# A change to a kernel

A Trainium2 kernel in raw Bass. Each change is traced through the code before it is run; then its result is given, and at the end why.

## The inputs

The reference program's inputs, by name, type and shape:

~~~text
x: float32 [8, 256, 1024]
ctx_4096: float32 [8, 256, 1024]
L0_xattn_Wq: float32 [1024, 1024]
L0_xattn_bq: float32 [1024]
L0_xattn_Wk: float32 [1024, 1024]
L0_xattn_bk: float32 [1024]
L0_ffn_qweight: int32 [128, 1024]
L0_ffn_qzeros: int32 [8, 128]
L0_ffn_scales: float32 [8, 1024]
L0_ffn_bias: float32 [1024]
L0_ffn_g_idx: int32 [1024]
~~~

## The kernel

This version passes the check below. Parts that the changes do not touch are left out, as marked.

~~~python
from contextlib import ExitStack
import concourse.bass as bass
from concourse import mybir
ALU = mybir.AluOpType
ACT = mybir.ActivationFunctionType
AX_X = mybir.AxisListType.X
F32 = mybir.dt.float32
F32R = mybir.dt.float32r
BF16 = mybir.dt.bfloat16
I32 = mybir.dt.int32
P = 128
HALF = 512
EPS = 1e-5
NIB = 4
MASK = (1 << NIB) - 1
QUADRANTS = (0, 32, 64)
def wait(eng, sem, events):
    if not (isinstance(events, int) and events <= 0):
        eng.wait_ge(sem, events)
class Count:
    def __init__(self, sem, start=0):
        self.sem, self.start = sem, start
    def wait(self, eng, events):
        if isinstance(events, int) and events <= 0:
            return
        eng.wait_ge(self.sem, events + self.start)
class Order:
    def __init__(self, eng, sem):
        self.eng, self.sem, self.base, self.k = eng, sem, 0, 0
    def link(self, ins):
        ins.then_inc(self.sem, 1)
        self.k += 1
        self.eng.wait_ge(self.sem, self.base + self.k)
# ... lines 34 to 36 left out
    def enter(self, turn, per_turn):
        self.start, self.per_turn = self.base + self.k, per_turn
        self.base, self.k = self.start + turn * per_turn, 0
    def leave(self, turns):
        assert self.k == self.per_turn, (self.k, self.per_turn)
        self.base, self.k = self.start + turns * self.per_turn, 0
def xattn_ffn_kernel(nc, x, ctx, Wq, bq, Wk, bk, qweight, qzeros, scales, bias, g_idx, out):
    B, S, D = x.shape
    G = scales.shape[0]
    assert ctx.shape == x.shape and S == 2 * P and D == 2 * HALF and bq.shape[0] == D
    NB = D // P
    QT = S // P
    PACK = 32 // NIB
    assert NB == PACK == 8 and qweight.shape[0] == P
    SCALE = 1.0 / float(D) ** 0.5
    TILES = B * QT
    x_rows = x.rearrange("b (t p) d -> b p t d", p=P)
    ctx_rows = ctx.rearrange("b (t p) d -> b p t d", p=P)
    out_tiles = out.rearrange("b (t p) d -> (b t) p d", p=P)
    wq_rows = Wq.rearrange("(p c) i -> p c i", c=NB)
    wk_rows = Wk.rearrange("(p c) j -> p c j", c=NB)
    x1_dram = nc.dram_tensor("x1_scratch", [B * QT, P, D], F32).ap()
    x1_batches = x1_dram.rearrange("(b t) p d -> b p t d", t=QT)
    with ExitStack() as stack:
        def sb(name, shape, dt):
            return stack.enter_context(nc.sbuf_tensor(name, shape, dt))
        def sem(name):
            return stack.enter_context(nc.semaphore(name))
        started = []
        def count(name, start):
            started.append(Count(sem(name), start))
            return started[-1]
        proj_hi = sb("proj_hi", [P, NB, D], F32R)
        proj_lo = sb("proj_lo", [P, NB, D], F32R)
        DW = D + 2
        SEG = DW // 3
        shared = sb("shared", [P, 2 * NB * DW], F32R)
        def part(n, blocks):
            return shared[:, n * 2 * D:(n + 1) * 2 * D].rearrange("p (a n) -> p a n", a=blocks)
        def flat(v):
            return v.rearrange("p a n -> p (a n)")
# ... lines 78 to 85 left out
        wf = sb("wf", [P, NB, D], F32)
        xin = sb("xin", [P, QT, D], F32)
        cin = sb("cin", [P, QT, D], F32)
        xres = sb("xres", [P, QT, D], F32)
# ... lines 90 to 93 left out
        pT_hi = wq_pt[:, 0:QT * S].rearrange("p (k q) -> p k q", k=QT)
        pT_lo = wq_pt[:, D:D + QT * S].rearrange("p (k q) -> p k q", k=QT)
        wrow = sb("wrow", [P, D], F32)
# ... lines 97 to 100 left out
        KT = QUADRANTS[-1] + G
# ... lines 102 to 116 left out
        pairs = sb("pairs", [P, 11, 2], F32)
        rstd, power, ccur, rmax, nmax, ebias, esum, rsum, ones2 = (pairs[:, i, :] for i in range(9))
        cdot = pairs[:, 9:11, :]
        bank = [stack.enter_context(nc.psum_tensor(f"bank{i}", [P, HALF], F32)) for i in range(8)]
# ... lines 121 to 130 left out
        s_g, s_w = sem("gathered"), count("weights_half_made", 1)
        s_u, s_wr, s_wrow, s_cons = sem("u_summed"), sem("wrow_summed"), sem("wrow_copied"), sem("u_beta_done")
        s_x0, s_xl, s_stat, s_rstd, s_xn = sem("first_x_loaded"), sem("x_loaded"), sem("ln_stats"), sem("ln_rstd"), sem("xn_done")
        s_xtr, s_xhi, s_xlo = sem("xn_transposed"), sem("xT_hi_done"), sem("xT_lo_done")
        s_cl, s_ctr, s_chi, s_clo = sem("ctx_loaded"), sem("ctx_transposed"), sem("cT_hi_done"), sem("cT_lo_done")
        s_t, s_thi, s_tlo = sem("t_step"), sem("tT_hi_done"), sem("tT_lo_done")
        s_sc, s_eb, s_e = sem("scored"), sem("exp_bias"), sem("exp_done")
        s_ptr, s_phi, s_plo = sem("prob_transposed"), sem("pT_hi_done"), sem("pT_lo_done")
        s_cnhi, s_cnlo = sem("cn_hi_done"), sem("cn_lo_done")
        s_pv, s_x1, s_xrl, s_x1st = count("pv_summed", 1), count("x1_done", 1), sem("xres_loaded"), count("x1_stored", 1)
        s_dot = sem("row_terms")
        s_whi, s_wlo = [[sem(f"w_{n}_done{i}") for i in range(2)] for n in ("hi", "lo")]
        s_yl = [sem(f"x1_loaded{i}") for i in range(4)]
        s_bias = sem("bias_loaded")
        s_ystat, s_yrstd, s_yn, s_yb = sem("y_stats"), sem("y_rstd"), sem("yn_done"), sem("x1_plus_bias")
        s_ytr, s_yhi, s_ylo = sem("yn_transposed"), sem("yT_hi_done"), count("yT_lo_done", 1)
        s_ff, s_o = count("ffn_summed", 1), count("out_done", 4)
        s_st = [count(f"out_stored{i}", 1) for i in range(4)]
        s_dve, s_act, s_pool = sem("vector_order"), sem("scalar_order"), sem("gpsimd_order")
        s_pass = sem("wait_passed")
        wk_stage = [cin[:, 0, :], cin[:, 1, :], xin[:, 0, :], xin[:, 1, :]]
        wq_stage = [xres[:, i, :].rearrange("p (c i) -> p c i", c=NB) for i in range(2)]
        y_slot = [xin[:, 0, :], xin[:, 1, :], cin[:, 0, :], cin[:, 1, :]]
        yn_slot = [wrow[:, :], xres[:, 0, :]]
        bias_rows = xres[:, 1, :]
        y_bank = [[bank[5], bank[6]], [bank[7], bank[4]]]
        def pv_bank(g, last):
            return bank[((7, 3, 2, 4) if last else (7, 6, 0, 1))[g]]
        gid_i = wf[0:KT, 4, :].bitcast(I32)
        gid_f = wf[0:KT, 3, :]
        sc_f = wf[0:KT, 5, :]
        qz = wf[0:G, 2, 0:P].bitcast(I32)
        qz_n = wf[0:G, 6, :].bitcast(I32)
        LOOP_M = NB // 2 - 1
        UNROLL = 4
        LOOP_F = TILES // UNROLL - 1
        block = stack.enter_context(nc.Block())
        NU = NB // 2
# ... lines 169 to 172 left out
        def _(sp):
            for c in started:
                sp.sem_inc(c.sem, c.start)
            def load_wq(b, slot):
                sp.dma_start(wq_stage[slot], wq_rows[:, :, bass.ds(b * P, P)]).then_inc(s_wql[slot], 16)
            load_wq(0, 0)
            for c in range(NB):
                if c == 0:
                    for r, row in enumerate((bq, bk)):
                        sp.dma_start(bcols[:, r, :], row.rearrange("(p c) -> p c", c=NB)).then_inc(s_small, 16)
                if c >= 4:
                    sp.wait_ge(s_wklo, c - 3)
                sp.dma_start(wk_stage[c % 4], wk_rows[:, c, :]).then_inc(s_wkl[c % 4], 16)
                if c == 5:
                    load_wq(1, 1)
            sp.wait_ge(s_const, 6)
            for q in QUADRANTS:
                sp.dma_start(gid_i[q:q + G, :], g_idx.rearrange("(o n) -> o n", o=1).broadcast_to([G, D])
# ... lines 191 to 204 left out
            def batch(b, last=False):
                s_x1st.wait(sp, 16 * (b - 1))
                sp.dma_start(xres[:, :, :], x_rows[b - 1]).then_inc(s_xrl, 16)
                sp.wait_ge(s_xtr, NU * (b + 1))
                sp.wait_ge(s_dot, b + 1)
                if last:
                    for t in range(2):
                        sp.dma_start(y_slot[t], x1_dram[t]).then_inc(s_yl[t], 16)
                else:
                    sp.dma_start(xin[:, :, :], x_rows[b + 1]).then_inc(s_xl, 16)
                s_x1.wait(sp, 4 * b)
                sp.dma_start(x1_batches[b - 1], xres[:, :, :]).then_inc(s_x1st.sem, 16)
                if not last:
                    load_ctx(b + 1)
            def load_ctx(b):
                sp.wait_ge(s_cnlo, 4 * b)
                sp.wait_ge(s_ctr, NU * b)
                sp.dma_start(cin[:, :, :], ctx_rows[b]).then_inc(s_cl, 16)
            load_ctx(1)
            sp.wait_ge(s_wqlo, 2 * NB)
            with sp.Fori(1, B - 1) as b:
                batch(b)
            batch(B - 1, last=True)
            sp.wait_ge(s_cnlo, 4 * B)
            sp.wait_ge(s_ctr, NU * B)
            sp.dma_start(y_slot[2], x1_dram[2]).then_inc(s_yl[2], 16)
            s_x1st.wait(sp, 16 * (B - 1))
            sp.dma_start(xres[:, :, :], x_rows[B - 1]).then_inc(s_xrl, 16)
            s_x1.wait(sp, 4 * B)
            sp.dma_start(x1_batches[B - 1], xres[:, :, :]).then_inc(s_x1st.sem, 16)
            s_x1st.wait(sp, 16 * B)
            sp.dma_start(bias_rows, bias.rearrange("(o n) -> o n", o=1).broadcast_to([P, D])).then_inc(s_bias, 16)
            def tile(k, j, ahead):
                if ahead:
                    s = (j + 3) % UNROLL
                    s_st[s].wait(sp, 16 * k if j == 0 else 16 * (k + 1))
                    sp.dma_start(y_slot[s], x1_dram[UNROLL * k + j + 3]).then_inc(s_yl[s], 16)
                s_o.wait(sp, 2 * (UNROLL * k + j) + 2)
                sp.dma_start(out_tiles[UNROLL * k + j], y_slot[j]).then_inc(s_st[j].sem, 16)
            with sp.Fori(0, LOOP_F) as k:
                for j in range(UNROLL):
                    tile(k, j, True)
            for j in range(UNROLL):
                tile(LOOP_F, j, j == 0)
            for j in range(UNROLL):
                s_st[j].wait(sp, 16 * (LOOP_F + 1))
        @block.gpsimd
        def _(pool):
            order = Order(pool, s_pool)
            order.link(pool.memset(ident[:, :], 0.0))
            pool.affine_select(out=ident[:, :], in_=ident[:, :], compare_op=ALU.not_equal, fill=1.0,
                               base=0, pattern=[[-1, P]], channel_multiplier=1).then_inc(s_const, 1)
            pool.memset(power[:, :], -0.5).then_inc(s_const, 1)
            pool.memset(bhl_wide[:, 2 * NB:].bitcast(F32), 0.0).then_inc(s_const, 1)
            pool.memset(ones2[:, :], 1.0).then_inc(s_const, 1)
            pool.memset(gid_i, 0).then_inc(s_const, 1)
            pool.memset(sc_f, 0.0).then_inc(s_const, 1)
            pool.memset(zz[:, :], 0.0).then_inc(s_const, 1)
            order.link(pool.memset(pidi[:, :], 0))
            for q in QUADRANTS:
                order.link(pool.iota(pidi[q:q + G, :], [[0, 1]], base=0, channel_multiplier=1))
            pool.sem_inc(s_const, 1)
            def rsqrt(n, stat, var, done, made):
                pool.wait_ge(stat, n)
                pool.tensor_tensor(made, var, power[:, 0:made.shape[1]], ALU.pow).then_inc(done, 1)
            pool.wait_ge(s_tab[1], 16 * len(QUADRANTS))
            order.link(pool.tensor_tensor(sc_f, sc_f, sc_f, ALU.add))
            order.link(pool.tensor_copy(s3[:, :], sc_f))
            for lo, hi in ((32, 64), (64, KT), (64, KT)):
                order.link(pool.tensor_tensor(sc_f[lo:hi, :], sc_f[lo:hi, :], s3[lo:hi, :], ALU.subtract))
                order.link(pool.tensor_copy(s3[lo:hi, :], sc_f[lo:hi, :]))
            pool.sem_inc(s_tbl, 1)
            pool.wait_ge(s_const, 7)
            rsqrt(1, s_stat, mv[:, :, 1], s_rstd, rstd[:, :])
            rsqrt(2, s_stat, mv[:, :, 1], s_rstd, rstd[:, :])
            def tile_rsqrt(t):
                rsqrt(t + 1, s_ystat, mv[:, 0, 1:2], s_yrstd, rstd[:, 0:1])
            def ctx_lo(b):
                for h in range(2 * QT):
                    kt, cols = h // 2, slice(h % 2 * HALF, (h % 2 + 1) * HALF)
                    pool.wait_ge(s_cnhi, QT * b + kt + 1)
                    pool.tensor_tensor(cn_lo[:, kt, cols], cin[:, kt, cols], cn_hi[:, kt, cols].bitcast(F32),
                                       ALU.subtract).then_inc(s_cnlo, 1)
            ctx_lo(0)
            with pool.Fori(1, B - 1) as b:
                rsqrt(b + 2, s_stat, mv[:, :, 1], s_rstd, rstd[:, :])
                ctx_lo(b)
            tile_rsqrt(0)
            ctx_lo(B - 1)
            for t in range(NB // 2, NB):
                pool.wait_ge(s_whi[1], t - 3)
                pool.tensor_tensor(proj_lo[:, t, :], wf[:, t, :], proj_hi[:, t, :].bitcast(F32),
                                   ALU.subtract).then_inc(s_wlo[1], 1)
            def add_bias(t, j):
                pool.wait_ge(s_yn, t + 1)
                pool.tensor_tensor(y_slot[j], y_slot[j], bias_rows, ALU.add).then_inc(s_yb, 1)
            tile_rsqrt(1)
            pool.wait_ge(s_bias, 16)
            def tile(k, j, ahead=True):
                add_bias(UNROLL * k + j, j)
                if ahead:
                    tile_rsqrt(UNROLL * k + j + 2)
            with pool.Fori(0, LOOP_F) as k:
                for j in range(UNROLL):
                    tile(k, j)
            for j in range(UNROLL):
                tile(LOOP_F, j, j < 2)
        @block.scalar
        def _(act):
            def copy(out_, in_):
                return act.activation(out_, in_, ACT.Copy)
# ... lines 316 to 347 left out
            def x_hi(b, u):
                act.wait_ge(s_xtr, NU * b + u + 1)
                wait(act, s_t, NB * (b - 1) + 2 * u + 2)
                copy(flat(xT_hi[:, blocks(u), :]), bank[5][:, :]).then_inc(s_xhi, 1)
# ... lines 352 to 367 left out
            def p_hi(b):
                act.wait_ge(s_ptr, b + 1)
                s_pv.wait(act, 4 * b)
                copy(pT_hi.rearrange("p k q -> p (k q)"), bank[4][:, :]).then_inc(s_phi, 1)
            def exps(b):
                act.wait_ge(s_eb, b + 1)
                wait(act, s_ptr, b)
                s_x1.wait(act, 4 * b)
                for q in range(QT):
                    act.activation(prob[:, q, :], bank[4][:, q * S:(q + 1) * S], ACT.Exp, bias=ebias[:, q:q + 1],
                                   scale=SCALE, accum_out=esum[:, q:q + 1]).then_inc(s_e, 1)
            def w_hi(t):
                s_w.wait(act, 2 * t + 2)
                copy(proj_hi[:, t, :], wf[:, t, :]).then_inc(s_whi[t // 4], 1)
            def batch(b, first=False, last=False):
                for i in range(NB):
                    if first:
                        first_after(i)
                    elif i == 1:
                        x_hi(b, NU - 1)
                        p_hi(b - 1)
                    if i in c_unit_after:
                        c_hi(b, c_unit_after[i])
                act.wait_ge(s_t, NB * b + NB)
                if first:
                    act.wait_ge(s_cons, 2)
                for j in range(NB):
                    act.activation(tT_hi[:, j, :], bank[j // 2][:, j % 2 * S:(j % 2 + 1) * S], ACT.Identity,
                                   bias=ucol[:, j:j + 1]).then_inc(s_thi, 1)
                if not last:
                    x_hi(b + 1, 0)
                else:
                    for t in range(NB // 2, NB):
                        w_hi(t)
                s_pv.wait(act, 4 * b)
                act.wait_ge(s_cl, 16 * (b + 1))
                for kt in range(QT):
                    copy(cn_hi[:, kt, :], cin[:, kt, :]).then_inc(s_cnhi, 1)
                if not last:
                    x_hi(b + 1, 1)
                exps(b)
                if not last:
                    x_hi(b + 1, 2)
            batch(0, first=True)
            with act.Fori(1, B - 1) as b:
                batch(b)
            batch(B - 1, last=True)
            def y_hi(t, par):
                for h in range(2):
                    act.wait_ge(s_ytr, 2 * t + h + 1)
                    s_ff.wait(act, 2 * (t - 1))
                    copy(yT_hi[par][:, h * HALF:(h + 1) * HALF], y_bank[par][h][:, :]).then_inc(s_yhi, 1)
            w_hi(0)
            y_hi(0, 0)
            p_hi(B - 1)
            for t in range(1, NB // 2):
                w_hi(t)
            with act.Fori(0, LOOP_F) as k:
                for j in range(UNROLL):
                    y_hi(UNROLL * k + j + 1, (j + 1) % 2)
            for j in range(UNROLL - 1):
                y_hi(UNROLL * LOOP_F + j + 1, (j + 1) % 2)
        @block.vector
        def _(dve):
            order = Order(dve, s_dve)
            def low(out_, full, hi, done):
                return dve.tensor_tensor(out_, full, hi.bitcast(F32), ALU.subtract).then_inc(done, 1)
# ... lines 435 to 528 left out
            def x_lo(b, u):
                dve.wait_ge(s_xhi, NU * b + u + 1)
                low(flat(xT_lo[:, blocks(u), :]), bank[5][:, :], flat(xT_hi[:, blocks(u), :]), s_xlo)
# ... lines 532 to 534 left out
            def p_lo(b):
                dve.wait_ge(s_phi, b + 1)
                low(pT_lo.rearrange("p k q -> p (k q)"), bank[4][:, :], pT_hi.rearrange("p k q -> p (k q)"), s_plo)
# ... lines 538 to 545 left out
            def current_terms(b):
                wait(dve, s_eb, b)
                order.link(dve.scalar_tensor_tensor(out=ccur[:, :], in0=cdot[:, 0, :], scalar=bsum[:, 1:2],
                                                    in1=cdot[:, 1, :], op0=ALU.add, op1=ALU.add))
# ... lines 550 to 561 left out
            def softmax_bias(b):
                dve.wait_ge(s_sc, b + 1)
                order.link(dve.tensor_reduce(rmax[:, :], bank[4][:, :].rearrange("p (q s) -> p q s", q=QT), AX_X, ALU.max))
                order.link(dve.tensor_tensor(nmax[:, :], rmax[:, :], ccur[:, :], ALU.add))
                order.link(dve.tensor_scalar(nmax[:, :], nmax[:, :], -SCALE, None, ALU.mult))
                dve.scalar_tensor_tensor(out=ebias[:, :], in0=ccur[:, :], scalar=SCALE, in1=nmax[:, :],
                                         op0=ALU.mult, op1=ALU.add).then_inc(s_eb, 1)
            def residual(b, g, last=False):
                if g == 0:
                    dve.wait_ge(s_e, QT * (b + 1))
                    order.link(dve.reciprocal(rsum[:, :], esum[:, :]))
                    dve.wait_ge(s_xrl, 16 * (b + 1))
                q, cols = g // 2, slice(g % 2 * HALF, (g % 2 + 1) * HALF)
                s_pv.wait(dve, 4 * b + g + 1)
                dve.scalar_tensor_tensor(out=xres[:, q, cols], in0=pv_bank(g, last)[:, :], scalar=rsum[:, q:q + 1],
                                         in1=xres[:, q, cols], op0=ALU.mult, op1=ALU.add).then_inc(s_x1.sem, 1)
            def y_stats(t, j, turn):
                dve.wait_ge(s_yl[j], 16 * (turn + 1))
                for h in range(2):
                    ins = dve.bn_stats(stats[:, 0, h, :], y_slot[j][:, h * HALF:(h + 1) * HALF])
                order.link_apart(ins, s_pass)
                order.link(dve.bn_aggr(mv[:, 0, :], stats[:, 0, :, :].rearrange("p h s -> p (h s)")))
                dve.tensor_scalar(mv[:, 0, 1:2], mv[:, 0, 1:2], EPS, None, ALU.add).then_inc(s_ystat, 1)
            def y_apply(t, j):
                dve.wait_ge(s_yrstd, t + 1)
                wait(dve, s_ytr, 2 * (t - 1))
                dve.tensor_scalar(yn_slot[j % 2].rearrange("p (t q) -> p q t", t=PACK),
                                  y_slot[j].rearrange("p (q t) -> p q t", t=PACK), mv[:, 0, 0:1], rstd[:, 0:1],
                                  ALU.subtract, ALU.mult).then_inc(s_yn, 1)
            def batch(b, first=False, last=False):
                for i in range(NB):
                    if first:
                        first_after(i)
                    elif i == 0:
                        row_terms(b)
                    elif i == 1:
                        x_lo(b, NU - 1)
                        p_lo(b - 1)
                    if i == 1:
                        current_terms(b)
                    if i in c_unit_after:
                        c_lo(b, c_unit_after[i])
                    if i == 3:
                        pick(b)
                    if i in (4, 6):
                        weights(b, (i - 4) // 2)
                    if i == 3 and not (first or last):
                        x_loaded(b + 1)
                        ln_sums(b + 1, 0)
                    if i == 4 and not first:
                        if last:
                            y_stats(0, 0, 0)
                        else:
                            ln_moments(ln_sums(b + 1, 1))
                    if i == 5 and not first:
                        if last:
                            y_apply(0, 0)
                        else:
                            ln_apply(b + 1)
                for j in range(NB):
                    dve.wait_ge(s_thi, NB * b + 2 * (j // 2) + 2)
                    dve.scalar_tensor_tensor(out=tT_lo[:, j, :], in0=bank[j // 2][:, j % 2 * S:(j % 2 + 1) * S],
                                             scalar=ucol[:, j:j + 1], in1=tT_hi[:, j, :].bitcast(F32),
                                             op0=ALU.add, op1=ALU.subtract).then_inc(s_tlo, 1)
                    if not first and j in (3, 5, 7):
                        residual(b - 1, (j - 3) // 2)
                if not first:
                    residual(b - 1, 3)
                if not last:
                    x_lo(b + 1, 0)
                    x_lo(b + 1, 1)
                softmax_bias(b)
                if not last:
                    x_lo(b + 1, 2)
            batch(0, first=True)
            with dve.Fori(1, B - 1) as b:
                order.enter(b - 1, 15)
# ... lines 639 to 641 left out
            def w_lo(t):
                dve.wait_ge(s_whi[0], t + 1)
                low(proj_lo[:, t, :], wf[:, t, :], proj_hi[:, t, :], s_wlo[0])
            def y_lo(t, par):
                for h in range(2):
                    dve.wait_ge(s_yhi, 2 * t + h + 1)
                    cols = slice(h * HALF, (h + 1) * HALF)
                    low(yT_lo[par][:, cols], y_bank[par][h][:, :], yT_hi[par][:, cols], s_ylo.sem)
            w_lo(0)
            y_lo(0, 0)
            p_lo(B - 1)
            for t in range(1, NB // 2):
                w_lo(t)
            for g in range(4):
                residual(B - 1, g, last=True)
            y_stats(1, 1, 0)
            s_x1st.wait(dve, 16 * B)
            y_apply(1, 1)
            def tile(k, j, ahead=2):
                t = UNROLL * k + j
                if ahead >= 1:
                    y_lo(t + 1, (j + 1) % 2)
                if ahead >= 2:
                    y_stats(t + 2, (j + 2) % UNROLL, k + (j + 2) // UNROLL)
                    y_apply(t + 2, (j + 2) % UNROLL)
                dve.wait_ge(s_yb, t + 1)
                for h in range(2):
                    s_ff.wait(dve, 2 * t + h + 1)
                    cols = slice(h * HALF, (h + 1) * HALF)
                    dve.tensor_tensor(y_slot[j][:, cols], bank[2 * (j % 2) + h][:, :], y_slot[j][:, cols],
                                      ALU.add).then_inc(s_o.sem, 1)
            with dve.Fori(0, LOOP_F) as k:
                order.enter(k, 2 * UNROLL)
                for j in range(UNROLL):
                    tile(k, j)
            order.leave(LOOP_F)
            for j in range(UNROLL):
                tile(LOOP_F, j, ahead=min(2, UNROLL - 1 - j))
        @block.tensor
        def _(pe):
            def three(out_, a_hi, a_lo, b_hi, b_lo, start, stop):
                pe.matmul(out_, a_hi, b_hi, start=start, stop=False, skip_group_check=True)
                pe.matmul(out_, a_hi, b_lo, start=False, stop=False, skip_group_check=True)
                return pe.matmul(out_, a_lo, b_hi, start=False, stop=stop, skip_group_check=True)
            def gather(t, h):
                cols = slice(h * HALF, (h + 1) * HALF)
                if isinstance(t, int) and t == 0 and h == 0:
                    pe.wait_ge(s_tbl, 2)
                    pe.wait_ge(s_wrow, 2)
                if h == 0:
                    pe.wait_ge(s_oh, t + 1)
                    wait(pe, s_plo, t)
                    s_x1.wait(pe, 4 * (t - 1))
                s_w.wait(pe, 2 * t + h)
                pe.matmul(bank[4][:, :], onehot[:, :], zz[:, cols], start=True, stop=True)
                pe.matmul(bank[7][:, :], onehot[:, :], s3[:, cols], start=True, stop=True).then_inc(s_g, 1)
# ... lines 698 to 738 left out
            def x_tr(b, u):
                src = x_first if isinstance(b, int) and b == 0 else xin
                if u == 0:
                    pe.wait_ge(s_xn, QT * (b + 1))
                    if isinstance(b, int) and b == 0:
                        s_mlo.wait(pe, 3 * NB)
                wait(pe, s_xlo, NU * b + u)
                for i in range(2):
                    for t in range(QT):
                        o, f = i * S + t * P, (2 * u + i) * P
                        ins = pe.transpose(bank[5][:, o:o + P], src[:, t, f:f + P], ident[:, :])
                ins.then_inc(s_xtr, 1)
            def c_tr(b, u):
                if u == 0:
                    pe.wait_ge(s_cl, 16 * (b + 1))
                    s_x1.wait(pe, 4 * (b - 1))
                    pe.wait_ge(s_cons, 3)
                wait(pe, s_clo, NU * b + u)
                for i in range(2):
                    for t in range(QT):
                        o, f = i * S + t * P, (2 * u + i) * P
                        ins = pe.transpose(bank[6][:, o:o + P], cin[:, t, f:f + P], ident[:, :])
                ins.then_inc(s_ctr, 1)
            def p_tr(b):
                pe.wait_ge(s_e, QT * (b + 1))
                for kt in range(QT):
                    for q in range(QT):
                        o = kt * S + q * P
                        ins = pe.transpose(bank[4][:, o:o + P], prob[:, q, kt * P:(kt + 1) * P], ident[:, :])
                ins.then_inc(s_ptr, 1)
            def pv(b, last=False):
                pe.wait_ge(s_plo, b + 1)
                pe.wait_ge(s_cnlo, 4 * (b + 1))
                s_w.wait(pe, 2 * NB if last else 2 * b + 4)
                for g in range(4):
                    q, cols = g // 2, slice(g % 2 * HALF, (g % 2 + 1) * HALF)
                    if g == 1 and not last:
                        pe.wait_ge(s_clo, NU * (b + 2))
                    if g >= 2 and not last:
                        pe.wait_ge(s_tlo, NB * (b + 1) + 2 * (g - 1))
                    for kt in range(QT):
                        ins = three(pv_bank(g, last)[:, :], pT_hi[:, kt, q * P:(q + 1) * P], pT_lo[:, kt, q * P:(q + 1) * P],
                                    cn_hi[:, kt, cols], cn_lo[:, kt, cols], kt == 0, kt == QT - 1)
                    ins.then_inc(s_pv.sem, 1)
            def scores(b, last):
                pe.wait_ge(s_clo, NU * (b + 1))
                s_w.wait(pe, 2 * b + 2)
                for j in range(NB):
                    pe.wait_ge(s_tlo, NB * b + j + 1)
                    for q in range(QT):
                        qs = slice(q * P, (q + 1) * P)
                        ins = three(bank[4][:, q * S:(q + 1) * S], tT_hi[:, j, qs], tT_lo[:, j, qs],
                                    cT_hi[:, j, :], cT_lo[:, j, :], j == 0 and q == 0, j == NB - 1)
                    if j == NB // 2 and not last:
                        x_tr(b + 1, 1)
                ins.then_inc(s_sc, 1)
# ... lines 795 to 806 left out
            def batch(b, first=False, last=False):
                wait(pe, s_tlo, NB * b)
                s_x1.wait(pe, 4 * (b - 1))
                for i in range(NB):
                    pe.wait_ge(s_xlo, NU * b + i // 2 + 1)
                    for j in range(NB):
                        js = slice(j * P, (j + 1) * P)
                        ins = three(bank[j // 2][:, j % 2 * S:(j % 2 + 1) * S], proj_hi[:, i, js], proj_lo[:, i, js],
                                    xT_hi[:, i, :], xT_lo[:, i, :], i == 0 and j % 2 == 0, i == NB - 1)
                    ins.then_inc(s_t, 1)
                    if first:
                        first_after(i)
                    elif i == 1:
                        x_tr(b, NU - 1)
                        p_tr(b - 1)
                    if i in c_unit_after:
                        c_tr(b, c_unit_after[i])
                    if i in (4, 6):
                        gather(b, (i - 4) // 2)
                if not last:
                    x_tr(b + 1, 0)
                if not first:
                    pv(b - 1)
                scores(b, last)
                if not last:
                    x_tr(b + 1, 2)
            batch(0, first=True)
            with pe.Fori(1, B - 1) as b:
                batch(b)
            batch(B - 1, last=True)
            def y_tr(t, par):
                pe.wait_ge(s_yn, t + 1)
                s_ylo.wait(pe, 2 * (t - 1))
                for h in range(2):
                    for n in range(4):
                        ins = pe.transpose(y_bank[par][h][:, n * P:(n + 1) * P],
                                           yn_slot[par][:, (4 * h + n) * P:(4 * h + n + 1) * P], ident[:, :])
                    ins.then_inc(s_ytr, 1)
            s_x1.wait(pe, 4 * (B - 1))
            y_tr(0, 0)
            p_tr(B - 1)
            pv(B - 1, last=True)
            def ffn(k, j, ahead=True):
                t, par = UNROLL * k + j, j % 2
                for h in range(2):
                    cols = slice(h * HALF, (h + 1) * HALF)
                    s_o.wait(pe, 2 * (t - 2) + h + 1)
                    for n in range(NB):
                        if h == 0 and n % 4 == 0:
                            s_ylo.wait(pe, 2 * t + n // 4 + 1)
                        if h == 0 and j == 0:
                            pe.wait_ge(s_wlo[n // 4], n % 4 + 1)
                        ns = slice(n * P, (n + 1) * P)
                        ins = three(bank[2 * par + h][:, :], yT_hi[par][:, ns], yT_lo[par][:, ns],
                                    proj_hi[:, n, cols], proj_lo[:, n, cols], n == 0, n == NB - 1)
                    ins.then_inc(s_ff.sem, 1)
                    if h == 0 and ahead:
                        if j == 0 and not isinstance(k, int):
                            s_x1.wait(pe, 4 * B)
                        y_tr(t + 1, 1 - par)
            with pe.Fori(0, LOOP_F) as k:
                for j in range(UNROLL):
                    ffn(k, j)
            for j in range(UNROLL):
                ffn(LOOP_F, j, j < UNROLL - 1)
_INS = ['x', 'ctx_4096', 'L0_xattn_Wq', 'L0_xattn_bq', 'L0_xattn_Wk', 'L0_xattn_bk', 'L0_ffn_qweight',
        'L0_ffn_qzeros', 'L0_ffn_scales', 'L0_ffn_bias', 'L0_ffn_g_idx']
def kernel(**inputs):
    import numpy as np
    import concourse.bacc as bacc
    from concourse.bass_utils import run_bass_kernel_spmd
    nc = bacc.Bacc("TRN2", target_bir_lowering=False, num_devices=1)
    arrays, args = {}, []
    for name in _INS:
        a = np.ascontiguousarray(inputs[name])
        arrays[f"in_{name}"] = a
        args.append(nc.dram_tensor(f"in_{name}", a.shape, mybir.dt.from_np(a.dtype), kind="ExternalInput").ap())
    out = nc.dram_tensor("out", arrays["in_x"].shape, F32, kind="ExternalOutput").ap()
    xattn_ffn_kernel(nc, *args, out)
    return run_bass_kernel_spmd(nc, [arrays], core_ids=[0]).results[0]["out"]
~~~

## The check

Each version is built for the chip and then run in the instruction-level simulator with its race detector on. The run must end, and the outputs must be finite and agree with the reference within bounds. A version can fail by a data race, a semaphore race, a deadlock, NaN or inf, wrong values, a read of memory that it has not written, or a refusal by the build. The simulator fills memory that was never written with NaN and refuses most reads of bytes that still belong to an earlier tile.

## Change 1, to the kernel above

~~~diff
--- before.py
+++ after.py
@@ -134,7 +134,7 @@
         s_xtr, s_xhi, s_xlo = sem("xn_transposed"), sem("xT_hi_done"), sem("xT_lo_done")
         s_cl, s_ctr, s_chi, s_clo = sem("ctx_loaded"), sem("ctx_transposed"), sem("cT_hi_done"), sem("cT_lo_done")
         s_t, s_thi, s_tlo = sem("t_step"), sem("tT_hi_done"), sem("tT_lo_done")
-        s_sc, s_eb, s_e = sem("scored"), sem("exp_bias"), sem("exp_done")
+        s_sc, s_eb, s_e, s_rs = sem("scored"), sem("exp_bias"), sem("exp_done"), sem("sum_inverted")
         s_ptr, s_phi, s_plo = sem("prob_transposed"), sem("pT_hi_done"), sem("pT_lo_done")
         s_cnhi, s_cnlo = sem("cn_hi_done"), sem("cn_lo_done")
         s_pv, s_x1, s_xrl, s_x1st = count("pv_summed", 1), count("x1_done", 1), sem("xres_loaded"), count("x1_stored", 1)
@@ -151,11 +151,11 @@
         wk_stage = [cin[:, 0, :], cin[:, 1, :], xin[:, 0, :], xin[:, 1, :]]
         wq_stage = [xres[:, i, :].rearrange("p (c i) -> p c i", c=NB) for i in range(2)]
         y_slot = [xin[:, 0, :], xin[:, 1, :], cin[:, 0, :], cin[:, 1, :]]
-        yn_slot = [wrow[:, :], xres[:, 0, :]]
-        bias_rows = xres[:, 1, :]
+        yn_slot = [wrow[:, :], wf[:, NB // 2, :]]
+        bias_rows = wf[:, NB // 2 + 1, :]
         y_bank = [[bank[5], bank[6]], [bank[7], bank[4]]]
-        def pv_bank(g, last):
-            return bank[((7, 3, 2, 4) if last else (7, 6, 0, 1))[g]]
+        def pv_bank(g, kind):
+            return bank[{"": (7, 6, 0, 1), "last but one": (0, 1, 2, 3), "last": (2, 3, 5, 6)}[kind][g]]
         gid_i = wf[0:KT, 4, :].bitcast(I32)
         gid_f = wf[0:KT, 3, :]
         sc_f = wf[0:KT, 5, :]
@@ -175,16 +175,15 @@
                 sp.sem_inc(c.sem, c.start)
             def load_wq(b, slot):
                 sp.dma_start(wq_stage[slot], wq_rows[:, :, bass.ds(b * P, P)]).then_inc(s_wql[slot], 16)
-            load_wq(0, 0)
             for c in range(NB):
-                if c == 0:
+                if c == 1:
+                    load_wq(0, 0)
                     for r, row in enumerate((bq, bk)):
                         sp.dma_start(bcols[:, r, :], row.rearrange("(p c) -> p c", c=NB)).then_inc(s_small, 16)
                 if c >= 4:
                     sp.wait_ge(s_wklo, c - 3)
                 sp.dma_start(wk_stage[c % 4], wk_rows[:, c, :]).then_inc(s_wkl[c % 4], 16)
-                if c == 5:
-                    load_wq(1, 1)
+            load_wq(1, 1)
             sp.wait_ge(s_const, 6)
             for q in QUADRANTS:
                 sp.dma_start(gid_i[q:q + G, :], g_idx.rearrange("(o n) -> o n", o=1).broadcast_to([G, D])
@@ -210,12 +209,11 @@
                 if last:
                     for t in range(2):
                         sp.dma_start(y_slot[t], x1_dram[t]).then_inc(s_yl[t], 16)
-                else:
-                    sp.dma_start(xin[:, :, :], x_rows[b + 1]).then_inc(s_xl, 16)
+                    return
+                sp.dma_start(xin[:, :, :], x_rows[b + 1]).then_inc(s_xl, 16)
                 s_x1.wait(sp, 4 * b)
                 sp.dma_start(x1_batches[b - 1], xres[:, :, :]).then_inc(s_x1st.sem, 16)
-                if not last:
-                    load_ctx(b + 1)
+                load_ctx(b + 1)
             def load_ctx(b):
                 sp.wait_ge(s_cnlo, 4 * b)
                 sp.wait_ge(s_ctr, NU * b)
@@ -225,27 +223,32 @@
             with sp.Fori(1, B - 1) as b:
                 batch(b)
             batch(B - 1, last=True)
+            sp.wait_ge(s_wlo[1], 2)
+            sp.dma_start(bias_rows, bias.rearrange("(o n) -> o n", o=1).broadcast_to([P, D])).then_inc(s_bias, 16)
+            s_x1.wait(sp, 4 * (B - 1))
+            sp.dma_start(x1_batches[B - 2], xres[:, :, :]).then_inc(s_x1st.sem, 16)
+            s_x1st.wait(sp, 16 * (B - 1))
+            sp.dma_start(xres[:, :, :], x_rows[B - 1]).then_inc(s_xrl, 16)
             sp.wait_ge(s_cnlo, 4 * B)
             sp.wait_ge(s_ctr, NU * B)
             sp.dma_start(y_slot[2], x1_dram[2]).then_inc(s_yl[2], 16)
-            s_x1st.wait(sp, 16 * (B - 1))
-            sp.dma_start(xres[:, :, :], x_rows[B - 1]).then_inc(s_xrl, 16)
+            def tile(k, j, ahead=True):
+                t, slot, turn = UNROLL * k + j, j % UNROLL, j // UNROLL
+                if ahead:
+                    free = (j - 1) % UNROLL
+                    s_st[free].wait(sp, 16 * (k + (j - 1) // UNROLL + 1))
+                    sp.dma_start(y_slot[free], x1_dram[t + 3]).then_inc(s_yl[free], 16)
+                s_o.wait(sp, 2 * t + 2)
+                sp.dma_start(out_tiles[t], y_slot[slot]).then_inc(s_st[slot].sem, 16)
+            tile(0, 0)
             s_x1.wait(sp, 4 * B)
             sp.dma_start(x1_batches[B - 1], xres[:, :, :]).then_inc(s_x1st.sem, 16)
             s_x1st.wait(sp, 16 * B)
-            sp.dma_start(bias_rows, bias.rearrange("(o n) -> o n", o=1).broadcast_to([P, D])).then_inc(s_bias, 16)
-            def tile(k, j, ahead):
-                if ahead:
-                    s = (j + 3) % UNROLL
-                    s_st[s].wait(sp, 16 * k if j == 0 else 16 * (k + 1))
-                    sp.dma_start(y_slot[s], x1_dram[UNROLL * k + j + 3]).then_inc(s_yl[s], 16)
-                s_o.wait(sp, 2 * (UNROLL * k + j) + 2)
-                sp.dma_start(out_tiles[UNROLL * k + j], y_slot[j]).then_inc(s_st[j].sem, 16)
             with sp.Fori(0, LOOP_F) as k:
-                for j in range(UNROLL):
-                    tile(k, j, True)
-            for j in range(UNROLL):
-                tile(LOOP_F, j, j == 0)
+                for j in range(1, UNROLL + 1):
+                    tile(k, j)
+            for j in range(1, UNROLL):
+                tile(LOOP_F, j, ahead=False)
             for j in range(UNROLL):
                 s_st[j].wait(sp, 16 * (LOOP_F + 1))
         @block.gpsimd
@@ -290,25 +293,28 @@
                 rsqrt(b + 2, s_stat, mv[:, :, 1], s_rstd, rstd[:, :])
                 ctx_lo(b)
             tile_rsqrt(0)
-            ctx_lo(B - 1)
             for t in range(NB // 2, NB):
                 pool.wait_ge(s_whi[1], t - 3)
                 pool.tensor_tensor(proj_lo[:, t, :], wf[:, t, :], proj_hi[:, t, :].bitcast(F32),
                                    ALU.subtract).then_inc(s_wlo[1], 1)
-            def add_bias(t, j):
+                if t == NB // 2:
+                    tile_rsqrt(1)
+            ctx_lo(B - 1)
+            pool.wait_ge(s_bias, 16)
+            def add_bias(t, slot):
                 pool.wait_ge(s_yn, t + 1)
-                pool.tensor_tensor(y_slot[j], y_slot[j], bias_rows, ALU.add).then_inc(s_yb, 1)
-            tile_rsqrt(1)
-            pool.wait_ge(s_bias, 16)
-            def tile(k, j, ahead=True):
-                add_bias(UNROLL * k + j, j)
-                if ahead:
-                    tile_rsqrt(UNROLL * k + j + 2)
+                pool.tensor_tensor(y_slot[slot], y_slot[slot], bias_rows, ALU.add).then_inc(s_yb, 1)
+            def tile(k, j):
+                t = UNROLL * k + j
+                add_bias(t, j % UNROLL)
+                if not isinstance(k, int) or t + 2 < TILES:
+                    tile_rsqrt(t + 2)
+            tile(0, 0)
             with pool.Fori(0, LOOP_F) as k:
-                for j in range(UNROLL):
+                for j in range(1, UNROLL + 1):
                     tile(k, j)
-            for j in range(UNROLL):
-                tile(LOOP_F, j, j < 2)
+            for j in range(1, UNROLL):
+                tile(LOOP_F, j)
         @block.scalar
         def _(act):
             def copy(out_, in_):
@@ -372,7 +378,7 @@
             def exps(b):
                 act.wait_ge(s_eb, b + 1)
                 wait(act, s_ptr, b)
-                s_x1.wait(act, 4 * b)
+                wait(act, s_rs, b)
                 for q in range(QT):
                     act.activation(prob[:, q, :], bank[4][:, q * S:(q + 1) * S], ACT.Exp, bias=ebias[:, q:q + 1],
                                    scale=SCALE, accum_out=esum[:, q:q + 1]).then_inc(s_e, 1)
@@ -394,20 +400,18 @@
                 for j in range(NB):
                     act.activation(tT_hi[:, j, :], bank[j // 2][:, j % 2 * S:(j % 2 + 1) * S], ACT.Identity,
                                    bias=ucol[:, j:j + 1]).then_inc(s_thi, 1)
-                if not last:
-                    x_hi(b + 1, 0)
-                else:
-                    for t in range(NB // 2, NB):
-                        w_hi(t)
+                if last:
+                    return
+                x_hi(b + 1, 0)
+                ctx_hi(b)
+                x_hi(b + 1, 1)
+                exps(b)
+                x_hi(b + 1, 2)
+            def ctx_hi(b):
                 s_pv.wait(act, 4 * b)
                 act.wait_ge(s_cl, 16 * (b + 1))
                 for kt in range(QT):
                     copy(cn_hi[:, kt, :], cin[:, kt, :]).then_inc(s_cnhi, 1)
-                if not last:
-                    x_hi(b + 1, 1)
-                exps(b)
-                if not last:
-                    x_hi(b + 1, 2)
             batch(0, first=True)
             with act.Fori(1, B - 1) as b:
                 batch(b)
@@ -417,16 +421,19 @@
                     act.wait_ge(s_ytr, 2 * t + h + 1)
                     s_ff.wait(act, 2 * (t - 1))
                     copy(yT_hi[par][:, h * HALF:(h + 1) * HALF], y_bank[par][h][:, :]).then_inc(s_yhi, 1)
-            w_hi(0)
             y_hi(0, 0)
+            for t in range(NB // 2, NB):
+                w_hi(t)
+            exps(B - 1)
+            for t in range(NB // 2):
+                w_hi(t)
             p_hi(B - 1)
-            for t in range(1, NB // 2):
-                w_hi(t)
+            ctx_hi(B - 1)
             with act.Fori(0, LOOP_F) as k:
-                for j in range(UNROLL):
-                    y_hi(UNROLL * k + j + 1, (j + 1) % 2)
-            for j in range(UNROLL - 1):
-                y_hi(UNROLL * LOOP_F + j + 1, (j + 1) % 2)
+                for j in range(1, UNROLL + 1):
+                    y_hi(UNROLL * k + j, j % 2)
+            for j in range(1, UNROLL):
+                y_hi(UNROLL * LOOP_F + j, j % 2)
         @block.vector
         def _(dve):
             order = Order(dve, s_dve)
@@ -566,14 +573,17 @@
                 order.link(dve.tensor_scalar(nmax[:, :], nmax[:, :], -SCALE, None, ALU.mult))
                 dve.scalar_tensor_tensor(out=ebias[:, :], in0=ccur[:, :], scalar=SCALE, in1=nmax[:, :],
                                          op0=ALU.mult, op1=ALU.add).then_inc(s_eb, 1)
-            def residual(b, g, last=False):
+            def invert_sum(b):
+                dve.wait_ge(s_e, QT * (b + 1))
+                s_x1.wait(dve, 4 * b)
+                order.link(dve.reciprocal(rsum[:, :], esum[:, :]))
+                dve.sem_inc(s_rs, 1)
+            def residual(b, g, kind=""):
                 if g == 0:
-                    dve.wait_ge(s_e, QT * (b + 1))
-                    order.link(dve.reciprocal(rsum[:, :], esum[:, :]))
                     dve.wait_ge(s_xrl, 16 * (b + 1))
                 q, cols = g // 2, slice(g % 2 * HALF, (g % 2 + 1) * HALF)
                 s_pv.wait(dve, 4 * b + g + 1)
-                dve.scalar_tensor_tensor(out=xres[:, q, cols], in0=pv_bank(g, last)[:, :], scalar=rsum[:, q:q + 1],
+                dve.scalar_tensor_tensor(out=xres[:, q, cols], in0=pv_bank(g, kind)[:, :], scalar=rsum[:, q:q + 1],
                                          in1=xres[:, q, cols], op0=ALU.mult, op1=ALU.add).then_inc(s_x1.sem, 1)
             def y_stats(t, j, turn):
                 dve.wait_ge(s_yl[j], 16 * (turn + 1))
@@ -597,6 +607,7 @@
                     elif i == 1:
                         x_lo(b, NU - 1)
                         p_lo(b - 1)
+                        invert_sum(b - 1)
                     if i == 1:
                         current_terms(b)
                     if i in c_unit_after:
@@ -623,16 +634,16 @@
                     dve.scalar_tensor_tensor(out=tT_lo[:, j, :], in0=bank[j // 2][:, j % 2 * S:(j % 2 + 1) * S],
                                              scalar=ucol[:, j:j + 1], in1=tT_hi[:, j, :].bitcast(F32),
                                              op0=ALU.add, op1=ALU.subtract).then_inc(s_tlo, 1)
-                    if not first and j in (3, 5, 7):
+                    if not (first or last) and j in (3, 5, 7):
                         residual(b - 1, (j - 3) // 2)
+                if last:
+                    return
                 if not first:
                     residual(b - 1, 3)
-                if not last:
-                    x_lo(b + 1, 0)
-                    x_lo(b + 1, 1)
+                x_lo(b + 1, 0)
+                x_lo(b + 1, 1)
                 softmax_bias(b)
-                if not last:
-                    x_lo(b + 1, 2)
+                x_lo(b + 1, 2)
             batch(0, first=True)
             with dve.Fori(1, B - 1) as b:
                 order.enter(b - 1, 15)
@@ -647,36 +658,49 @@
                     dve.wait_ge(s_yhi, 2 * t + h + 1)
                     cols = slice(h * HALF, (h + 1) * HALF)
                     low(yT_lo[par][:, cols], y_bank[par][h][:, :], yT_hi[par][:, cols], s_ylo.sem)
-            w_lo(0)
+            def y_norm(t, slot, turn):
+                y_stats(t, slot, turn)
+                y_apply(t, slot)
             y_lo(0, 0)
+            y_stats(1, 1, 0)
+            softmax_bias(B - 1)
+            for g in range(2):
+                residual(B - 2, g, "last but one")
+            for g in range(2, 4):
+                w_lo(g - 2)
+                residual(B - 2, g, "last but one")
+            w_lo(2)
+            w_lo(3)
             p_lo(B - 1)
-            for t in range(1, NB // 2):
-                w_lo(t)
-            for g in range(4):
-                residual(B - 1, g, last=True)
-            y_stats(1, 1, 0)
-            s_x1st.wait(dve, 16 * B)
+            invert_sum(B - 1)
+            dve.wait_ge(s_wlo[1], 1)
             y_apply(1, 1)
-            def tile(k, j, ahead=2):
-                t = UNROLL * k + j
-                if ahead >= 1:
-                    y_lo(t + 1, (j + 1) % 2)
-                if ahead >= 2:
-                    y_stats(t + 2, (j + 2) % UNROLL, k + (j + 2) // UNROLL)
-                    y_apply(t + 2, (j + 2) % UNROLL)
+            def out_tile(t, par, slot):
                 dve.wait_ge(s_yb, t + 1)
                 for h in range(2):
                     s_ff.wait(dve, 2 * t + h + 1)
                     cols = slice(h * HALF, (h + 1) * HALF)
-                    dve.tensor_tensor(y_slot[j][:, cols], bank[2 * (j % 2) + h][:, :], y_slot[j][:, cols],
+                    dve.tensor_tensor(y_slot[slot][:, cols], bank[2 * par + h][:, :], y_slot[slot][:, cols],
                                       ALU.add).then_inc(s_o.sem, 1)
+            y_lo(1, 1)
+            out_tile(0, 0, 0)
+            for g in range(4):
+                residual(B - 1, g, "last")
+            y_norm(2, 2, 0)
+            def tile(k, j):
+                t = UNROLL * k + j
+                if not isinstance(k, int) or t + 1 < TILES:
+                    y_lo(t + 1, (j + 1) % 2)
+                if not isinstance(k, int) or t + 2 < TILES:
+                    y_norm(t + 2, (j + 2) % UNROLL, k + (j + 2) // UNROLL)
+                out_tile(t, j % 2, j % UNROLL)
             with dve.Fori(0, LOOP_F) as k:
                 order.enter(k, 2 * UNROLL)
-                for j in range(UNROLL):
+                for j in range(1, UNROLL + 1):
                     tile(k, j)
             order.leave(LOOP_F)
-            for j in range(UNROLL):
-                tile(LOOP_F, j, ahead=min(2, UNROLL - 1 - j))
+            for j in range(1, UNROLL):
+                tile(LOOP_F, j)
         @block.tensor
         def _(pe):
             def three(out_, a_hi, a_lo, b_hi, b_lo, start, stop):
@@ -766,21 +790,22 @@
                         o = kt * S + q * P
                         ins = pe.transpose(bank[4][:, o:o + P], prob[:, q, kt * P:(kt + 1) * P], ident[:, :])
                 ins.then_inc(s_ptr, 1)
-            def pv(b, last=False):
+            def pv(b, kind=""):
                 pe.wait_ge(s_plo, b + 1)
                 pe.wait_ge(s_cnlo, 4 * (b + 1))
-                s_w.wait(pe, 2 * NB if last else 2 * b + 4)
+                if not kind:
+                    s_w.wait(pe, 2 * b + 4)
                 for g in range(4):
                     q, cols = g // 2, slice(g % 2 * HALF, (g % 2 + 1) * HALF)
-                    if g == 1 and not last:
+                    if g == 1 and not kind:
                         pe.wait_ge(s_clo, NU * (b + 2))
-                    if g >= 2 and not last:
+                    if g >= 2 and not kind:
                         pe.wait_ge(s_tlo, NB * (b + 1) + 2 * (g - 1))
                     for kt in range(QT):
-                        ins = three(pv_bank(g, last)[:, :], pT_hi[:, kt, q * P:(q + 1) * P], pT_lo[:, kt, q * P:(q + 1) * P],
+                        ins = three(pv_bank(g, kind)[:, :], pT_hi[:, kt, q * P:(q + 1) * P], pT_lo[:, kt, q * P:(q + 1) * P],
                                     cn_hi[:, kt, cols], cn_lo[:, kt, cols], kt == 0, kt == QT - 1)
                     ins.then_inc(s_pv.sem, 1)
-            def scores(b, last):
+            def scores(b, last=False):
                 pe.wait_ge(s_clo, NU * (b + 1))
                 s_w.wait(pe, 2 * b + 2)
                 for j in range(NB):
@@ -823,13 +848,13 @@
                         c_tr(b, c_unit_after[i])
                     if i in (4, 6):
                         gather(b, (i - 4) // 2)
-                if not last:
-                    x_tr(b + 1, 0)
+                if last:
+                    return
+                x_tr(b + 1, 0)
                 if not first:
                     pv(b - 1)
-                scores(b, last)
-                if not last:
-                    x_tr(b + 1, 2)
+                scores(b)
+                x_tr(b + 1, 2)
             batch(0, first=True)
             with pe.Fori(1, B - 1) as b:
                 batch(b)
@@ -842,33 +867,43 @@
                         ins = pe.transpose(y_bank[par][h][:, n * P:(n + 1) * P],
                                            yn_slot[par][:, (4 * h + n) * P:(4 * h + n + 1) * P], ident[:, :])
                     ins.then_inc(s_ytr, 1)
-            s_x1.wait(pe, 4 * (B - 1))
+            pe.wait_ge(s_clo, NU * B)
             y_tr(0, 0)
+            scores(B - 1, last=True)
+            pv(B - 2, "last but one")
             p_tr(B - 1)
-            pv(B - 1, last=True)
-            def ffn(k, j, ahead=True):
+            def ffn(k, j):
                 t, par = UNROLL * k + j, j % 2
+                first = isinstance(k, int) and j == 0
+                order = [*range(NB // 2, NB), *range(NB // 2)] if first else range(NB)
                 for h in range(2):
                     cols = slice(h * HALF, (h + 1) * HALF)
+                    if first:
+                        s_x1.wait(pe, 4 * (B - 2) + h + 1)
                     s_o.wait(pe, 2 * (t - 2) + h + 1)
-                    for n in range(NB):
-                        if h == 0 and n % 4 == 0:
-                            s_ylo.wait(pe, 2 * t + n // 4 + 1)
-                        if h == 0 and j == 0:
+                    if h == 0:
+                        s_ylo.wait(pe, 2 * t + 2)
+                    for m, n in enumerate(order):
+                        if first and h == 0:
                             pe.wait_ge(s_wlo[n // 4], n % 4 + 1)
                         ns = slice(n * P, (n + 1) * P)
                         ins = three(bank[2 * par + h][:, :], yT_hi[par][:, ns], yT_lo[par][:, ns],
-                                    proj_hi[:, n, cols], proj_lo[:, n, cols], n == 0, n == NB - 1)
+                                    proj_hi[:, n, cols], proj_lo[:, n, cols], m == 0, m == NB - 1)
                     ins.then_inc(s_ff.sem, 1)
-                    if h == 0 and ahead:
-                        if j == 0 and not isinstance(k, int):
-                            s_x1.wait(pe, 4 * B)
+                    if h == 0 and not first and (not isinstance(k, int) or t + 1 < TILES):
                         y_tr(t + 1, 1 - par)
+            ffn(0, 0)
+            s_w.wait(pe, 2 * NB)
+            pe.wait_ge(s_plo, B)
+            y_tr(1, 1)
+            s_x1.wait(pe, 4 * (B - 1))
+            pv(B - 1, "last")
+            s_x1.wait(pe, 4 * B)
             with pe.Fori(0, LOOP_F) as k:
-                for j in range(UNROLL):
+                for j in range(1, UNROLL + 1):
                     ffn(k, j)
-            for j in range(UNROLL):
-                ffn(LOOP_F, j, j < UNROLL - 1)
+            for j in range(1, UNROLL):
+                ffn(LOOP_F, j)
 _INS = ['x', 'ctx_4096', 'L0_xattn_Wq', 'L0_xattn_bq', 'L0_xattn_Wk', 'L0_xattn_bk', 'L0_ffn_qweight',
         'L0_ffn_qzeros', 'L0_ffn_scales', 'L0_ffn_bias', 'L0_ffn_g_idx']
 def kernel(**inputs):
~~~

### Trace

1. The diff, in order:
- Semaphore `s_rs` is added.
- `yn_slot[1]` and `bias_rows` move from `xres` to `wf` blocks 4 and 5. `pv_bank` gains kinds: "last but one" is banks 0,1,2,3 and "last" is 2,3,5,6.
- SP start: `load_wq(0, 0)` and the bcols loads come after wk load 0, and `load_wq(1, 1)` after all wk loads.
- SP tail: the last batch returns early. The bias load, the x1 store of B-2, the xres reload, `y_slot[2]` and `tile(0, 0)` follow, and loops run j=1..4.
- Pool: `tile_rsqrt(1)` comes inside the proj_lo loop, `ctx_lo(B - 1)` after it, and tile 0 is peeled.
- Scalar: exps waits `s_rs`. The tail order is y_hi(0), w_hi 4..7, exps, w_hi 0..3, p_hi, ctx_hi.
- Vector: `invert_sum` is split out. The last batch ends after tT_lo, and the tail is reordered with tile 0 peeled.
- PE: `pv(B-2)` and scores(B-1) move past `y_tr(0, 0)`. `ffn(0, 0)` is peeled with block order 4..7,0..3.

2. Sizes. `gather(b, ...)` and `w_hi(t)` for eight t need B=8. Then TILES=16 and LOOP_F=3.

3. Start: can the later `load_wq(1, 1)` block? It now follows `sp.wait_ge(s_wklo, 4)` (c=7), where before it followed s_wklo 2. A hang needs the splitters to consume Wq slot 1 before producing the fourth wk low. Those lines (wk_split, wq_split, wq_turn) are left out, so nothing printed shows it. The staging buffers are disjoint: wk in cin/xin, wq in xres.

4. `s_rs`. In batch b at i==1 Vector waits `s_e` 2b and `s_x1` 4(b-1), links the reciprocal, then does `sem_inc(s_rs)`. The link's wait precedes the increment, so s_rs=b means esum of b-1 has been read. exps(b) waits s_rs>=b. For b=7, invert_sum(6) runs inside batch 7. Is rsum overwritten while still in use? invert_sum(7) waits s_x1 28, which is residual(6) finished. The loop's count of links is unchanged: the reciprocal moved within the same iteration, so 15 stays.

5. PE tail, banks. `s_clo` 32 frees bank 6. Bank 5's last x_lo was waited at i=6,7 of batch 7 (s_xlo 32). `y_tr(0, 0)` writes 5 and 6 after s_yn 1. scores(7) writes bank 4 after s_w 16, so weights has finished with banks 4 and 7, and it waits s_tlo up to 64. pv(6) then writes banks 0..3, whose Scalar and Vector readers finished with s_tlo 64. `p_tr(7)` waits s_e 16, after softmax_bias(7) and both exps have read bank 4.

6. `ffn(0, 0)` writes bank 0 after s_x1 25 and bank 1 after 26. residual(6,0) and (6,1) read exactly those. `y_tr(1, 1)` writes banks 7 and 4 after s_plo 8, so p_lo(7) has left bank 4. pv(7,"last") writes 2,3 after s_x1 28, and 5,6 after `s_ylo` 2 was waited in ffn(0,0). Loop ffn(1) uses banks 2,3 and y_tr(2,0) uses 5,6, both after `s_x1.wait(pe, 4 * B)`. That is covered.

7. Does anything overwrite live cn or pT data? p_hi(7) and ctx_hi(7) both wait s_pv 28, so pv(6) is over. ctx_lo(7) waits s_cnhi. cin becomes `y_slot[2]` only after s_cnlo 32 and s_ctr 32. `y_slot[3]` is loaded in SP `tile(0, 0)` behind the same waits. There `s_st[3].wait` gets 16*(0-1+1)=0 and is skipped, correctly, since slot 3 has had no store.

8. wf blocks. Bias goes to block 5 by DMA after `s_wlo[1]` >= 2. Pool's increments follow t=4 and t=5, and each waited s_whi[1], so Scalar's read of block 5 is done as well. y_apply(1,1) writes block 4 after s_wlo[1] >= 1. Pool reads bias after s_bias 16. PE reads block 4 after s_yn 2. No reader of the old contents remains.

9. proj overwritten early? w_hi(4..7) on Scalar follow the wait on s_t 64, so the projection matmuls are finished. proj_lo follows s_whi. In ffn(0,0) the order 4..7,0..3 waits `s_wlo[1]` 1..4, then `s_wlo[0]` 1..4. start=True falls on m==0 and stop on m==7, so accumulation is right. Each half is a separate bank.

10. yT aliases: y_hi(0,0) now runs before scores(7), so an overlay on tT or cT would be destroyed. The definitions of yT_hi and yT_lo are left out. An overlay on xT would be safe, since all xT matmuls precede y_tr on PE, whose matmuls complete in order by the Trainium skill's "TensorE: Matmul & The Clock Gate". The printed lines show no fault.

11. Statistics. y_stats(1) writes mv after y_lo(0,0), which implies s_yhi, s_ytr and s_yn 1, so y_apply(0) has read mv and rstd. y_stats(2) comes after y_lo(1,1), which implies s_yn 2. rsqrt(2) waits s_ystat 3, later still. wrow is rewritten by y_apply(2) only after s_ytr 2, and block 4 by y_apply(3) after s_ytr 4.

12. Is there a cycle in the tail? Vector: y_lo(0), y_stats(1), softmax_bias(7) (needs s_sc), residual(6) (needs pv(6)), w_lo 0..3, p_lo(7), invert, y_apply(1), y_lo(1), out 0, residual(7).
- Scalar: y_hi(0), w_hi 4..7, exps(7) (needs s_eb 8), w_hi 0..3, p_hi(7), ctx_hi(7), y_hi(1).
- Pool: rsqrt(0), block 4, rsqrt(1) (needs y_stats(1)), blocks 5..7, ctx_lo(7), bias, add_bias(0).
- PE: scores(7) and pv(6) need only earlier work. p_tr(7) needs exps(7). ffn(0) needs w_lo 3. y_tr(1) needs y_apply(1), which does not need ffn. pv(7) needs ctx_lo(7).
- SP: block 5 low, bias, s_x1 28, store, xres reload, y_slot[2], then output 0, then s_x1 32. residual(7) needs xrl 128, whose load is issued before SP waits on output 0.
No cycle.

13. Loop indices. SP j=1,k=0: free=0, s_st[0]>=16, loads tile 4. j=4,k=2: tile 12, free=3, s_st[3]>=48, loads tile 15. The tail outputs 13,14,15. Vector j=4: tile 4k+6 in slot 2, turn k+1. Tail j=1 normalizes 15 in slot 3, turn 3, which matches four loads. Loop links: four norms at two links each give 8, as `order.enter(k, 2 * UNROLL)` states. Pool's rsqrts are 2, then 3..14, then 15. Scalar runs 1..12 and then 13..15. ffn(1) waits s_o at 2*(-1)+1+4=3, below the start of 4.

14. DRAM scratch. xres is reloaded for x[7] after s_x1st 112. Batch 7 is stored after s_x1 32, and SP waits 16*8 before the loop reads further tiles. Tiles 0..3 were stored in batches 0 and 1, and s_x1st 96 came before.

15. Weighing: every printed path closes. The riskiest new access is y_apply's write and the bias DMA into wf blocks 4 and 5, closed by `dve.wait_ge(s_wlo[1], 1)` and `sp.wait_ge(s_wlo[1], 2)`. What remains is unseen: the yT overlay and the Wq start order. The forecast is a pass.

Verdict before the run: it passes the check (chance of passing: 80 in 100).

### Result

The version passed the check.

## Why change 1 passed

A near version failed with a data race:

~~~text
RaceCondition: Single-core race (core 0)
WRITE(pairs) without proper synchronization with prior op READ(pairs) which is DVE instruction #486, but this WRITE is only synchronized with DVE instructions through #484.
[cut]
~~~

From that version to this one:

~~~diff
--- before.py
+++ after.py
@@ -576,4 +576,5 @@
             def invert_sum(b):
                 dve.wait_ge(s_e, QT * (b + 1))
+                s_x1.wait(dve, 4 * b)
                 order.link(dve.reciprocal(rsum[:, :], esum[:, :]))
                 dve.sem_inc(s_rs, 1)
~~~

The fragile place is `rsum`, a slice of `pairs`. `residual` reads it as its scalar, and the reciprocal rewrites it for the next batch.

In the passing kernel the reciprocal followed `dve.wait_ge(s_e, QT * (b + 1))`, and `exps(b)` had first done `s_x1.wait(act, 4 * b)`. So `s_e` implied that the previous batch's residuals were finished. The change makes `exps` wait on `s_rs` instead, which only shows that `esum` was read.

Inside the batches PE's `s_x1.wait(pe, 4 * (b - 1))` still orders it, through `p_tr`, `p_hi` and `p_lo`. In the tail, `pv(B - 2, "last but one")` and `p_tr(B - 1)` wait for no residual of B-2, so `p_lo(B - 1)` carries no such order.

`s_x1.wait(dve, 4 * b)` in `invert_sum` closes this: for b=7 it needs 28 events, all residuals through batch 6.

The near version lacks exactly that line. Its message names a WRITE of `pairs` against the READ by DVE #486, with order only through #484. The pair is likely the reciprocal of `invert_sum(B - 1)` against a `residual(B - 2, ...)`; the message does not name them. The rule, from the message, is that program order on DVE does not count as synchronization. The Trainium skill's VectorE page measures only same-engine read-after-write; the effect of this write-after-read on a chip was not run.

The trace in hindsight. Step 4 decided it: it asked whether `rsum` is overwritten in use and closed it with the wait for `s_x1` 28. It did not note that the old protection went through `exps`, and step 15 ranked `wf` blocks 4 and 5 as riskiest instead.

Step 10 is false in "y_hi(0,0) now runs before scores(7)": only `y_tr(0, 0)` precedes the scores on PE, while `y_hi(0, 0)` on Scalar may overlap them.

Steps 3 and 10 rested on left-out lines. In the simulator the result settles both doubts: the later `load_wq(1, 1)` does not deadlock, and the placement of `yT_hi` and `yT_lo` gives no race or wrong value.

To carry over. When a wait on one engine is replaced by a narrower semaphore, list what else that wait ordered through later semaphores, here the reuse of `rsum` on Vector. Check the peeled tail separately, because another engine's wait may cover the loop alone.
